# A change to a kernel

A Trainium2 kernel in raw Bass. Each change is traced through the code before it is run; then its result is given, and at the end why.

## The inputs

The reference program's inputs, by name, type and shape:

~~~text
x: float32 [4, 512, 128]
ctx_1024: float32 [4, 77, 128]
L0_xattn_Wq: float32 [128, 128]
L0_xattn_bq: float32 [128]
L0_xattn_Wk: float32 [128, 128]
L0_xattn_bk: float32 [128]
L0_xattn_Wv: float32 [128, 128]
L0_xattn_bv: float32 [128]
L0_xattn_Wo: float32 [128, 128]
L0_xattn_bo: float32 [128]
L0_ffn_w_router: float32 [8, 128]
L0_ffn_Wg: float32 [8, 256, 128]
L0_ffn_Wu: float32 [8, 256, 128]
L0_ffn_Wd: float32 [8, 128, 256]
L0_ffn_sg: float32 [256, 128]
L0_ffn_su: float32 [256, 128]
L0_ffn_sd: float32 [128, 256]
L1_attn_W_qkv: float32 [384, 128]
L1_xattn_ln_media_w: float32 [128]
L1_xattn_ln_media_b: float32 [128]
L1_xattn_ln_lat_w: float32 [128]
L1_xattn_ln_lat_b: float32 [128]
L1_xattn_Wq: float32 [128, 1024]
L1_xattn_bq: float32 [1024]
L1_xattn_Wkv: float32 [128, 2048]
L1_xattn_bkv: float32 [2048]
L1_xattn_Wout: float32 [1024, 128]
L1_xattn_bout: float32 [128]
L1_ffn_cn_w1: float32 [128, 128]
L1_ffn_cn_b1: float32 [128]
L1_ffn_cn_w2: float32 [128, 64]
L1_ffn_cn_b2: float32 [64]
L1_ffn_cn_w3: float32 [64, 32]
L1_ffn_cn_b3: float32 [32]
L1_ffn_cn_w4: float32 [32, 1]
L1_ffn_cn_b4: float32 [1]
L1_ffn_gc_w1: float32 [128, 64]
L1_ffn_gc_b1: float32 [64]
L1_ffn_gc_w2: float32 [64, 32]
L1_ffn_gc_b2: float32 [32]
L1_ffn_gc_w3: float32 [32, 1]
L1_ffn_gc_b3: float32 [1]
L1_ffn_adaptive_range: float32 [1]
~~~

## The kernel

This version passes the check below. Parts that the changes do not touch are left out, as marked.

~~~python
from contextlib import ExitStack
import concourse.bass as bass
from concourse import mybir
F32 = mybir.dt.float32
F32R = mybir.dt.float32r
U32 = mybir.dt.uint32
ACT = mybir.ActivationFunctionType
ALU = mybir.AluOpType
AX = mybir.AxisListType
P = 128
B, S, D = 4, 512, 128
NT = S // P
TILES = B * NT
CK = 77
NH = 16
DH = D // NH
DW = 64
INNER = NH * DW
NHP = NH // 2
PAIRS = B * NHP
KEYS = S + CK
KEYS_PAD = KEYS + 1
KB = (KEYS + P - 1) // P
E, HID = 8, 256
EXPERTS = E + 1
HB = HID // P
# ... lines 27 to 31 left out
LN_SCALE = 65536.0
SCALE_N = DH ** -0.5
SCALE_W = DW ** -0.5
D_NORMS = [("D", 0), ("D", 1), ("lat", 0), ("D", 2), ("lat", 1), ("D", 3), ("lat", 2), ("lat", 3)]
LN_KEYS = ([("A", b) for b in range(B)] + [("media", 0)] + [("B", b) for b in range(B)]
# ... lines 37 to 53 stand in the diff
    for c in range(CYCLES):
        for layer in range(4):
            t += [("cn", c, layer, b) for b in range(B)]
            if c == 0 and layer < 3:
# ... lines 58 to 72 stand in the diff
            if c == CYCLES - 1 and b >= 2:
                t += [("back", b - 2)]
            t += [("twist", c, b)]
    t += [("back", b) for b in range(B - 2, B)]
    return {key: n for n, key in enumerate(t)}
LA, LV = lane_a_tasks(), lane_v_tasks()
# ... lines 79 to 111 left out
def decoder(nc, x, ctx, wq0, bq0, wk0, bk0, wv0, bv0, wo0, bo0, w_router, w_g, w_u, w_d, s_g, s_u, s_d, w_qkv,
# ... lines 113 to 115 left out
    with es:
        def sb(name, shape, dt=F32):
            return es.enter_context(nc.sbuf_tensor(name, shape, dt))
        def sem(name):
            return es.enter_context(nc.semaphore(name))
        X_EVEN, X_ODD = sb("X_EVEN", [P, TILES, D]), sb("X_ODD", [P, TILES, D])
        XS = {"0": X_EVEN, "A": X_ODD, "B": X_EVEN, "C": X_ODD, "D": X_EVEN, "E": X_ODD}
        XT = sb("XT", [P, B, S])
        Y = sb("Y", [P, B, NT, D])
        BIG = sb("BIG", [P, 6656])
# ... lines 126 to 134 left out
        hmask = sb("hmask", [P, NH])
        hmask_s = sb("hmask_s", [P, NH])
        iota = sb("iota", [P, E])
        twist = sb("twist", [P, P])
        ctx_sb = sb("ctx_sb", [CK, B, D])
        wq0s, wk0s, wv0s, wo0s = (sb(n, [P, P]) for n in ("wq0s", "wk0s", "wv0s", "wo0s"))
        b0s = sb("b0s", [P, 3])
        bo0s = sb("bo0s", [P, D])
        wqkvT = sb("wqkvT", [P, 3, P])
        wrT = sb("wrT", [P, E])
        lnw = sb("lnw", [P, 4])
        wq1s = sb("wq1s", [P, INNER])
        wout1s = sb("wout1s", [P, INNER // P, D])
        b1s = sb("b1s", [P, 3, INNER // P])
        bout1s = sb("bout1s", [P, D])
        CB0, CB1 = bo0s, bout1s
        bv0b = sb("bv0b", [P, P])
# ... lines 152 to 160 left out
        v0x = sb("v0x", [CK, B, NH, DH + 1])
        mx0 = sb("mx0", [P, 2, NH])
        r0 = sb("r0", [P, 2, NH])
        lg = sb("lg", [P, B, NT, E])
        top = sb("top", [P, B, NT, E])
        topi = sb("topi", [P, B, NT, E], U32)
        topf = sb("topf", [P, B, NT, 2])
        dl = sb("dl", [P, B, NT])
        th0 = sb("th0", [P, B, NT])
        wtop = sb("wtop", [P, B, 2, NT])
        eq = sb("eq", [P, 2, NT, E])
        comb = sb("comb", [P, B, NT, E])
# ... lines 173 to 178 left out
        MEDT = sb("MEDT", [P, B, KEYS_PAD - S])
        QA = [[sb(f"QA{r}{h}", [P, S], F32R) for h in range(2)] for r in range(3)]
        KA = [[sb(f"KA{r}{h}", [P, KEYS_PAD], F32R) for h in range(2)] for r in range(3)]
        QB = [[sb(f"QB{r}{h}", [P, S], F32R) for h in range(2)] for r in range(3)]
# ... lines 183 to 188 left out
        VXA = sb("VXA", [P, 2, KB, NH, DW + 1])
        NW = HB * EXPERTS * D
        vflat = VXA[:].rearrange("p a j h d -> p (a j h d)")
        wgT, wuT, wdT = (vflat[:, NW * n:NW * n + NW].rearrange("p (k d) -> p k d", d=P) for n in range(3))
        DG = Y[:].rearrange("p b t d -> p b (t d)")
        RBv = BIG[:, 0:2048].rearrange("p (b n) -> p b n", b=B)
        EX = BIG[:, 2048:6144].rearrange("p (r t n) -> p r t n", r=2, t=NT)
        GX = REG[:, 0:1024].rearrange("p (r n) -> p r n", r=2)
# ... lines 197 to 204 stand in the diff
        SG = BIG[:, 0:2048].rearrange("p (r n) -> p r n", r=4)
        HX = BIG[:, 2048:5120].rearrange("p (r k n) -> p r k n", r=3, k=HB)
        QK = BIG[:, 0:4096].rearrange("p (b t n) -> p b t n", b=B, t=NT)
        VXv = REG[:, 2048:2048 + B * NT * (D + 1)].rearrange("p (b t n) -> p b t n", b=B, t=NT)
        KVB = BIG[:, 4096:4096 + B * (D + NH)].rearrange("p (b n) -> p b n", b=B)
        SSQ = BIG[:, 4672:4672 + B * 128].rearrange("p (b n) -> p b n", b=B)
        SQ = REG[:, 0:1024].rearrange("p (r t n) -> p r t n", r=2, t=2)
        QTD = XT
        LAT, LATT = Y, XT
        PX = BIG[:, 0:2048].rearrange("p (r n) -> p r n", r=4)
# ... lines 215 to 223 left out
        PS = es.enter_context(nc.psum_tensor("PS", [P, 8, 512], F32))
        def bank_a(n):
            return PS[:, 4 + n % 2, :]
        def bank_v(n):
            return PS[:, 6 + n % 2, :]
        x_in = [sem(f"x_in{b}") for b in range(B)]
        ctx_in, w0_in, moe_in, qkv_in, perc_in, cn_in, wkv_in = (sem(n) for n in ("ctx_in", "w0_in", "moe_in", "qkv_in", "perc_in", "cn_in", "wkv_in"))
        consts = sem("consts")
        a_full, a_free, v_full, v_free = (sem(n) for n in ("a_full", "a_free", "v_full", "v_free"))
        var_ready, rstd_ready, x_ready = sem("var_ready"), sem("rstd_ready"), sem("x_ready")
        dve_seq, act_seq = sem("dve_seq"), sem("act_seq")
# ... lines 235 to 241 stand in the diff
        qkv_ready, qk_copied, vx_ready, sqq_ready, ssq_ready, lnorm_ready, qkn_ready, kvb_ready = (
            sem(n) for n in ("qkv_ready", "qk_copied", "vx_ready", "sqq_ready", "ssq_ready", "lnorm_ready", "qkn_ready", "kvb_ready"))
        pj_full, pj_free, hi_ready, lo_ready = (sem(n) for n in ("pj_full", "pj_free", "hi_ready", "lo_ready"))
        mu_full, mu_free, cm_ready = (sem(n) for n in ("mu_full", "mu_free", "cm_ready"))
        c_in = [sem(f"c_in{r}") for r in range(3)]
        sw_ready, pw_ready, pv_ready, on_ready = (sem(n) for n in ("sw_ready", "pw_ready", "pv_ready", "on_ready"))
        gs_ready, coef_ready, state_ready, out_sem = (sem(n) for n in ("gs_ready", "coef_ready", "state_ready", "out_sem"))
        block = es.enter_context(nc.Block())
        N_W0, N_MOE, N_QKV, N_PERC, N_CN = 16 * 8, 16 * 6, 16 * 2, 16 * 10, 16 * 15
# ... lines 251 to 253 left out
        def xtile(k, b):
            return XS[k][:, NT * b:NT * b + NT, :]
        @block.sync
        def _(sp):
            for b in range(B):
                sp.dma_start(XS["0"][:, NT * b:NT * b + NT, :], x[b].rearrange("(t p) d -> p t d", p=P)).then_inc(x_in[b], 16)
            sp.dma_start(ctx_sb[:], ctx.rearrange("b k d -> k b d")).then_inc(ctx_in, 16)
            for dst, src in ((wq0s, wq0), (wk0s, wk0), (wv0s, wv0), (wo0s, wo0)):
                sp.dma_start(dst[:], src).then_inc(w0_in, 16)
            for n, src in enumerate((bq0, bk0, bv0)):
                sp.dma_start(b0s[:, n:n + 1], src.rearrange("(p a) -> p a", a=1)).then_inc(w0_in, 16)
            sp.dma_start(bo0s[:], bo0.partition_broadcast(P)).then_inc(w0_in, 16)
# ... lines 266 to 306 left out
        def _(pool):
# ... lines 308 to 326 left out
            for n, (fill, off) in enumerate(((1.0, -64), (-1.0, -64), (-1.0, 64), (1.0, 64))):
                cols = twist[:, 32 * n:32 * n + 32]
# ... lines 329 to 331 left out
            def settled(ins):
                setup[0] += 1
                ins.then_inc(bvb_ready, 1)
                pool.wait_ge(bvb_ready, setup[0])
# ... lines 336 to 339 left out
            def rstd(key):
                n = LN[key]
                rows = CK if key[0] == "media" else P
                pool.wait_ge(var_ready, n + 1)
                pool.tensor_tensor(rs[0:rows, n, :], ve[0:rows, n, :], half_neg[0:rows, 0:NT], ALU.pow).then_inc(rstd_ready, 1)
# ... lines 345 to 347 left out
            pool.wait_ge(w0_in, N_W0)
            settled(pool.tensor_copy(bv0b[:], b0s[:, 2:3].broadcast_to([P, P])))
# ... lines 350 to 353 left out
                    settled(pool.memset(KBt[r][h][lo:lo + DW, :].bitcast(F32), 0.0))
            for r in range(3):
                for h in range(2):
                    lo = DW * (1 - h)
                    settled(pool.memset(KBt[r][h][lo:lo + 1, :].bitcast(F32), 1.0))
# ... lines 359 to 371 stand in the diff
                rstd(key)
            pool.wait_ge(v_free, LV["cb1",] + 1)
            for b in range(B):
                pool.wait_ge(x_ready, LN["lat", b] + 1)
                pool.tensor_tensor(xtile("D", b), xtile("D", b), CB1[:].unsqueeze(1).broadcast_to([P, NT, D]), ALU.add).then_inc(xr_ready, 1)
            last_layers()
            for p in range(STEPS):
                if p % NHP == 1 and p > 1:
                    rstd(("E", p // NHP - 1))
# ... lines 381 to 384 left out
        def _(act):
            def evac(key, dst, rows=P, cols=512, func=ACT.Copy, shape=None, **kw):
                n = LA[key]
                act.wait_ge(a_full, n + 1)
                src = bank_a(n)[0:rows, 0:cols]
                if shape:
                    src = src.rearrange(shape[0], **shape[1])
                act.activation(dst, src, func, **kw).then_inc(a_free, 1)
            act.wait_ge(consts, N_CONST)
            for b in range(B):
                act.wait_ge(x_in[b], 16)
                for t in range(NT):
                    tt = NT * b + t
                    act.activation(BIG[:, 2048 + 128 * tt:2048 + 128 * tt + 128], XS["0"][:, tt, :], ACT.Square,
                                   accum_out=ss[:, tt:tt + 1]).then_inc(sq_ready, 1)
            for b in range(B):
# ... lines 401 to 420 stand in the diff
                    act.wait_ge(pv0_full, tt - 1)
                evac(("pT", tt, 0), PT0[:, tt % 2, 0:4, :].rearrange("p h n -> p (h n)"), rows=CK)
# ... lines 423 to 440 stand in the diff
            act.wait_ge(v_full, LV["down", B - 1, E] + 1)
            for b in range(B):
                for t in range(NT):
                    act.wait_ge(qkv_ready, NT * b + t + 1)
# ... lines 445 to 451 left out
            for b in range(B):
                act.wait_ge(ssq_ready, b + 1)
                act.activation(SSQ[:, b], SSQ[:, b], ACT.Ln, scale=LN_SCALE).then_inc(act_seq, 1)
            for b in range(B):
                act.wait_ge(act_seq, b + 1)
                act.activation(SSQ[:, b], SSQ[:, b], ACT.Exp, scale=-0.5, bias=lnb[:]).then_inc(lnorm_ready, 1)
            for b in range(B):
                act.wait_ge(qkn_ready, b + 1)
                qk = QK[:, b].rearrange("p t n -> p (t n)")
                act.activation(qk, qk, ACT.Exp).then_inc(act_seq, 1)
            for b in range(B):
                act.wait_ge(act_seq, B + b + 1)
                qk = QK[:, b].rearrange("p t n -> p (t n)")
                act.activation(qk, qk, ACT.Ln, bias=ones[:, 0:1]).then_inc(act_seq, 1)
# ... lines 466 to 470 left out
            def hi(key, h):
                kind, p = key
# ... lines 473 to 478 left out
                if kind == "Q":
                    dsts, width, bias = (QA[r][h][own, :], QB[r][h][own, :]), S, b1s[own, 0, hp:hp + 1]
                elif kind == "K":
                    dsts, width, bias = (KA[r][h][own, 0:S], KA[r][h][other, 0:S]), S, b1s[own, 1, hp:hp + 1]
                else:
                    dsts, width, bias = (KA[r][h][own, S:KEYS_PAD], KA[r][h][other, S:KEYS_PAD]), KEYS_PAD - S, b1s[own, 1, hp:hp + 1]
# ... lines 485 to 509 left out
            for c in range(CYCLES):
                for layer, (dst, func, scale, bias) in enumerate((
# ... lines 512 to 517 left out
                    if c == 0 and layer < 3:
                        gdst, rows, func, scale, bias = global_layers[layer]
                        evac(("gn", layer), gdst, rows=rows, cols=B, func=func, scale=scale, bias=bias)
        @block.vector
        def _(dve):
            count = [0]
            def link(ins):
                count[0] += 1
                ins.then_inc(dve_seq, 1)
                dve.wait_ge(dve_seq, count[0])
# ... lines 528 to 549 left out
            for b in range(B):
                dve.wait_ge(sq_ready, NT * (b + 1))
                cols = slice(NT * b, NT * b + NT)
                dve.tensor_scalar_max(ss[:, cols], ss[:, cols], 1e-37).then_inc(ss_ready, 1)
            for b in range(B):
                dve.wait_ge(rn_ready, b + 1)
                dve.tensor_tensor(DG[:, b, :].rearrange("p (t n) -> p t n", t=NT), ident[:].unsqueeze(1).broadcast_to([P, NT, P]),
                                  rn[:, NT * b:NT * b + NT].unsqueeze(2).broadcast_to([P, NT, P]), ALU.mult).then_inc(diag_ready, 1)
            def sims(b):
                for j in range(NT):
                    n = NT * b + j
                    dve.wait_ge(a_free, LA["rb", b] + 1)
                    link(dve.tensor_scalar(GX[:, n % 2, :], RBv[:, b, :], rn[:, n:n + 1], 1.0 / COS_EPS, ALU.mult, ALU.min))
                    dve.wait_ge(dots_ready, n + 1)
                    dve.wait_ge(sq_ready, TILES)
                    if b >= 2:
                        dve.wait_ge(v_full, LV["oA", b - 2] + 1)
                    dve.tensor_tensor(EX[:, b % 2, j, :], PS[:, j, :], GX[:, n % 2, :], ALU.mult).then_inc(sim_ready, 1)
            def out_a(b):
                n = LV["oA", b]
                cols = slice(NT * b, NT * b + NT)
                dve.wait_ge(exp_ready, NT * (b + 1))
                link(dve.reciprocal(rinv[:, cols], rsum[:, cols]))
                dve.wait_ge(v_full, n + 1)
                for t in range(NT):
                    ins = dve.scalar_tensor_tensor(Y[:, b, t, :], bank_v(n)[:, P * t:P * t + P], rinv[:, NT * b + t:NT * b + t + 1],
                                                   XS["0"][:, NT * b + t, :], ALU.mult, ALU.add)
                ins.then_inc(v_free, 1)
                dve.wait_ge(v_free, n + 1)
# ... lines 579 to 612 stand in the diff
                wide = PS[:, 0:2, 0:6 * CK].rearrange("p a (h k) -> p a h k", k=CK)
                rest = PS[:, 2, 0:4 * CK].rearrange("p (h k) -> p h k", k=CK)
                dve.tensor_reduce(mx0[:, r, 0:12].rearrange("p (a h) -> p a h", a=2), wide, AX.X, ALU.max)
                link(dve.tensor_reduce(mx0[:, r, 12:16], rest, AX.X, ALU.max))
                if tt >= 2:
                    dve.wait_ge(v_full, LV["pT", tt - 2, 3] + 1)
                    dve.wait_ge(a_full, LA["pT", tt - 2, 2] + 1)
                sm = SM[:, r, :].rearrange("p (h k) -> p h k", k=CK)
                dve.tensor_tensor(sm[:, 0:12, :].rearrange("p (a h) k -> p a h k", a=2), wide,
                                  mx0[:, r, 0:12].rearrange("p (a h) -> p a h", a=2).unsqueeze(3).broadcast_to([P, 2, 6, CK]), ALU.subtract)
                dve.tensor_tensor(sm[:, 12:16, :], rest, mx0[:, r, 12:16].unsqueeze(2).broadcast_to([P, 4, CK]),
                                  ALU.subtract).then_inc(s0_sub, 1)
            def y_b(b):
                n = LV["yB", b]
                dve.wait_ge(v_full, n + 1)
                dve.wait_ge(xr_ready, b + 1)
                dve.tensor_tensor(Y[:, b], bank_v(n).rearrange("p (t d) -> p t d", t=NT), xtile("A", b), ALU.add).then_inc(v_free, 1)
                dve.wait_ge(v_free, n + 1)
                norm_stats(("B", b), Y[:, b])
            def divide0(tt):
                b, t = divmod(tt, NT)
                dve.wait_ge(pv0_full, tt + 1)
                o = PS[:, 3, 0:NH * (DH + 1)].rearrange("p (h d) -> p h d", h=NH)
# ... lines 636 to 641 stand in the diff
                    max_sub(tt + 1)
                if tt % NT == 3 and tt > NT:
                    norm_apply(("B", tt // NT - 1), Y[:, tt // NT - 1], xtile("B", tt // NT - 1))
                if tt >= 2:
                    dve.wait_ge(pv0_full, tt - 1)
                for g in (1, 3):
                    n = LV["pT", tt, g]
                    dve.wait_ge(v_full, n + 1)
# ... lines 650 to 684 stand in the diff
                dve.wait_ge(u_ready, n + 1)
                if e_all >= 3:
                    dve.wait_ge(v_full, LV["down", (e_all - 3) // EXPERTS, (e_all - 3) % EXPERTS] + 1)
                dve.tensor_tensor(HX[:, e_all % 3, k, :], PS[:, 2 + n % 2, :], SG[:, n % 4, :], ALU.mult).then_inc(h_ready, 1)
            def accumulate(e_all):
                b, e = divmod(e_all, EXPERTS)
                n = LV["down", b, e]
                dve.wait_ge(v_full, n + 1)
                if e == E:
                    dve.tensor_tensor(Y[:, b], bank_v(n).rearrange("p (t d) -> p t d", t=NT), Y[:, b], ALU.add).then_inc(v_free, 1)
                else:
                    for t in range(NT):
                        ins = dve.scalar_tensor_tensor(Y[:, b, t, :], bank_v(n)[:, P * t:P * t + P], comb[:, b, t, e:e + 1],
                                                       XS["B"][:, NT * b + t, :] if e == 0 else Y[:, b, t, :], ALU.mult, ALU.add)
                    ins.then_inc(v_free, 1)
                dve.wait_ge(v_free, n + 1)
                if e == E:
                    norm(("C", b), Y[:, b], xtile("C", b))
            for k in range(HB):
                gate(k)
            for e_all in range(B * EXPERTS):
                if e_all + 1 < B * EXPERTS:
# ... lines 707 to 712 stand in the diff
                    dve.wait_ge(qk_copied, NT * b + t + 1)
                    dve.tensor_copy(VXv[:, b, t, 0:D], PS[:, t, 2 * D:3 * D]).then_inc(vx_ready, 1)
                dve.wait_ge(sqq_ready, 2 * b + 2)
                link(dve.tensor_reduce(SSQ[:, b], SQ.rearrange("p r t (h d) -> p (r t h) d", d=DH), AX.X, ALU.add))
                dve.tensor_scalar_max(SSQ[:, b], SSQ[:, b], L2_EPS ** 2).then_inc(ssq_ready, 1)
            for b in range(B):
                dve.wait_ge(lnorm_ready, b + 1)
                qk = QK[:, b].rearrange("p t (h d) -> p (t h) d", d=DH)
                dve.tensor_tensor(qk, qk, SSQ[:, b].unsqueeze(2).broadcast_to([P, NT * 2 * NH, DH]), ALU.mult).then_inc(qkn_ready, 1)
            for b in range(B):
                n = LV["kv", b]
                dve.wait_ge(v_full, n + 1)
# ... lines 725 to 727 left out
                dve.tensor_scalar_add(kse[:, b:b + 1], kv[:, D:D + 1], KSUM_EPS).then_inc(v_free, 1)
                dve.wait_ge(v_free, n + 1)
                dve.tensor_scalar_mul(KVB[:, b, D:D + NH], hmask[:], kse[:, b:b + 1]).then_inc(kvb_ready, 1)
            def out_d(b):
                for h in range(2):
                    n = LV["oD", b, h]
                    dve.wait_ge(v_full, n + 1)
# ... lines 735 to 737 left out
                    for t in range(2):
                        ins = dve.tensor_tensor(Y[:, b, 2 * h + t, :].rearrange("p (h d) -> p h d", h=NH),
# ... lines 740 to 743 left out
                link(dve.tensor_tensor(Y[:, b], Y[:, b], xtile("C", b), ALU.add))
            def apply_d(key):
                kind, b = key
                if kind == "D":
                    norm_apply(key, Y[:, b], xtile("D", b))
                else:
                    norm_apply(key, xtile("D", b), LAT[:, b])
            for i, key in enumerate(D_NORMS):
                kind, b = key
# ... lines 753 to 757 left out
                    norm_stats(key, xtile("D", b))
# ... lines 759 to 761 left out
            def lo(key, h):
                kind, p = key
# ... lines 764 to 767 left out
                if kind == "Q":
                    lead, dst, width, bias = QA[r][h][rows, :], QA[r][h][other, :], S, b1s[rows, 0, hp:hp + 1]
                elif kind == "K":
                    lead, dst, width, bias = KA[r][h][rows, 0:S], KBt[r][h][rows, 0:S], S, b1s[rows, 1, hp:hp + 1]
                else:
                    width = KEYS_PAD - S
                    lead, dst, bias = KA[r][h][rows, S:KEYS_PAD], KBt[r][h][rows, S:KEYS_PAD], b1s[rows, 1, hp:hp + 1]
                ins = dve.scalar_tensor_tensor(dst, PS[rows, 6 + n % 2, 0:width], bias, lead.bitcast(F32), ALU.add, ALU.subtract)
# ... lines 776 to 791 left out
            def task(key):
                kind = key[0]
# ... lines 794 to 805 left out
                    dve.tensor_tensor(Y[:, b], PS[:, 6 + n % 2, :].rearrange("p (t d) -> p t d", t=NT), xtile("D", b), ALU.add).then_inc(pj_free, 1)
                    dve.wait_ge(pj_free, n + 1)
                    norm(("E", b), Y[:, b], xtile("E", b))
# ... lines 809 to 869 left out
                dve.tensor_tensor(Y[:, b], bank_v(n).rearrange("p (t d) -> p t d", t=NT), xtile("E", b), ALU.add).then_inc(v_free, 1)
# ... lines 871 to 889 left out
        def _(pe):
            def lane_a(key, emit):
                n = LA[key]
                if n >= 2:
                    pe.wait_ge(a_free, n - 1)
                emit(bank_a(n)).then_inc(a_full, 1)
            def lane_v(key, emit):
                n = LV[key]
                if n >= 2:
                    pe.wait_ge(v_free, n - 1)
                emit(bank_v(n)).then_inc(v_full, 1)
            def mm(dst, lhsT, rhs, start=True, stop=True, **kw):
                return pe.matmul(dst, lhsT, rhs, start=start, stop=stop, **kw)
            def transposes(srcs, rows=P):
                def emit(bank):
                    for n, src in enumerate(srcs):
                        ins = pe.transpose(bank[0:src.shape[1], rows * n:rows * n + rows], src, ident[0:rows, 0:rows])
                    return ins
                return emit
            def tiles_of(x3):
                return [x3[:, t, :] for t in range(NT)]
# ... lines 911 to 913 left out
                lane_a(("xT", "A", b), transposes(tiles_of(xtile("0", b))))
            def dots(b):
                pe.wait_ge(diag_ready, b + 1)
                lane_a(("rb", b), lambda bank: mm(bank, ones[:], DG[:, b, :]))
                pe.wait_ge(a_free, LA["xT", "A", b] + 1)
                for j in range(NT):
                    if b:
                        pe.wait_ge(sim_ready, NT * (b - 1) + j + 1)
                    mm(PS[:, j, :], XT[:, b, P * j:P * j + P], XT[:, b, :]).then_inc(dots_ready, 1)
            def out_a(b):
                pe.wait_ge(exp_ready, NT * (b + 1))
                def emit(bank):
                    for i in range(NT):
                        for j in range(NT):
                            ins = mm(bank[:, P * i:P * i + P], EX[:, b % 2, j, P * i:P * i + P], XS["0"][:, NT * b + j, :],
# ... lines 929 to 969 stand in the diff
                    ins = mm(PS[:, n, 0:hn * CK], QT0[:, b, P * t:P * t + P], KBD[:, b, h0:h0 + hn, :].rearrange("p h k -> p (h k)"))
                ins.then_inc(s0_ready, 1)
            def turn0(tt):
                pe.wait_ge(p0_ready, tt + 1)
                sm = SM[:, tt % 2, :].rearrange("p (h k) -> p h k", k=CK)
                for g in range(4):
                    lane = lane_a if g % 2 == 0 else lane_v
                    lane(("pT", tt, g), transposes([sm[:, 4 * g + i, :] for i in range(4)]))
            def weigh0(tt):
                b = tt // NT
                pe.wait_ge(a_free, LA["pT", tt, 2] + 1)
                pe.wait_ge(v_free, LV["pT", tt, 3] + 1)
                if tt:
                    pe.wait_ge(pv0_free, tt)
                for h in range(NH):
                    ins = mm(PS[:, 3, (DH + 1) * h:(DH + 1) * (h + 1)], PT0[:, tt % 2, h, :], v0x[:, b, h, :])
                ins.then_inc(pv0_full, 1)
            def c_t(b):
                pe.wait_ge(pv0_free, NT * b + NT)
                lane_a(("cT", b), transposes([C0[:, b, t, :] for t in range(NT)]))
            def y_b(b):
                pe.wait_ge(a_free, LA["cT", b] + 1)
                def emit(bank):
                    for t in range(NT):
# ... lines 994 to 999 stand in the diff
                    scores0(tt + 1)
# ... lines 1001 to 1025 stand in the diff
                    n = HB * e_all + k
                    if n >= 2:
                        pe.wait_ge(silu_ready, n - 1)
                    mm(PS[:, n % 2, :], wgT[:, HB * e + k, :], XT[:, b, :]).then_inc(g_ready, 1)
                    if n >= 2:
                        pe.wait_ge(h_ready, n - 1)
                    mm(PS[:, 2 + n % 2, :], wuT[:, HB * e + k, :], XT[:, b, :]).then_inc(u_ready, 1)
            def down(e_all):
                b, e = divmod(e_all, EXPERTS)
                pe.wait_ge(h_ready, HB * (e_all + 1))
                def emit(bank):
                    for t in range(NT):
                        for k in range(HB):
                            ins = mm(bank[:, P * t:P * t + P], HX[:, e_all % 3, k, P * t:P * t + P], wdT[:, HB * e + k, :],
# ... lines 1040 to 1050 stand in the diff
                lane_a(("xT", "D", b), transposes(tiles_of(xtile("C", b))))
            for b in range(B):
                pe.wait_ge(a_free, LA["xT", "D", b] + 1)
                for t in range(NT):
                    if b:
                        pe.wait_ge(vx_ready, NT * (b - 1) + t + 1)
                    mm(PS[:, t, 0:3 * D], XT[:, b, P * t:P * t + P], wqkvT[:].rearrange("p k n -> p (k n)")).then_inc(qkv_ready, 1)
# ... lines 1058 to 1065 left out
            for b in range(B):
                pe.wait_ge(a_free, LA["qT", b] + 1)
                pe.wait_ge(kvb_ready, b + 1)
                for h in range(2):
                    def emit(bank):
                        for t in range(2):
                            tt = 2 * h + t
                            ins = mm(bank[:, (D + NH) * t:(D + NH) * (t + 1)], QTD[:, b, P * tt:P * tt + P], KVB[:, b, :])
                        return ins
                    lane_v(("oD", b, h), emit)
            for b in range(B):
                pe.wait_ge(x_ready, LN["lat", b] + 1)
# ... lines 1078 to 1125 left out
            def task(key):
# ... lines 1127 to 1129 left out
                bank = PS[:, 6 + n % 2, :]
                kind = key[0]
# ... lines 1132 to 1186 left out
                lane_a(("xT", "F", b), transposes(tiles_of(xtile("E", b))))
# ... lines 1188 to 1245 left out
~~~

## The check

Each version is built for the chip and then run in the instruction-level simulator with its race detector on. The run must end, and the outputs must be finite and agree with the reference within bounds. A version can fail by a data race, a semaphore race, a deadlock, NaN or inf, wrong values, a read of memory that it has not written, or a refusal by the build. The simulator fills memory that was never written with NaN and refuses most reads of bytes that still belong to an earlier tile. The race detector takes semaphore waits and drains, with what follows from them, as order. Queue order serves between TensorE's matmuls and transposes, except in the row-tile case below; on another engine it does not order a compute instruction's write after an earlier compute instruction's read, whatever the distance. It also counts as data races, when nothing orders them, two engines on one PSUM bank and 32-partition quadrant, reads included; two matmuls from different row tiles of one tiling mode into one bank and quadrant; and two Pool instructions in which different Q7 cores both read or both write the same 16 partitions, the cores being counted from each operand's start partition. A wait on an engine's compute instruction covers its earlier compute instructions. Most reads of SBUF or PSUM bytes last written under another tensor's name are refused, padding included.

## Change 1, to the kernel above

~~~diff
--- before.py
+++ after.py
@@ -37,17 +37,30 @@
            + [("C", b) for b in range(B)] + D_NORMS
            + [("E", b) for b in range(B)] + [("F", b) for b in range(B)])
 LN = {key: n for n, key in enumerate(LN_KEYS)}
+def between0(tt):
+    b, t = divmod(tt, NT)
+    work = []
+    if t == 1 and b:
+        work += [("cT", b - 1)]
+    if t == 1 and b + 1 < B:
+        work += [("q", b + 1)]
+    if t == 2 and b:
+        work += [("y", b - 1)]
+    if tt == 3:
+        work += [("media", 0)]
+    if t == 0 and b >= 2:
+        work += [("route", b - 2)]
+    return work
+LAST_ROUTER = 3
+BIAS_ROW = 5
 def lane_a_tasks():
     t = [("xT", "A", b) for b in range(B)] + [("rb", b) for b in range(B)]
-    t += [("ctxT",), ("mediaT",)]
-    for b in range(B):
-        t += [("xT", "B", b), ("qT0", b)]
+    t += [("ctxT",), ("xT", "B", 0), ("qT0", 0)]
     for tt in range(TILES):
         t += [("pT", tt, 0), ("pT", tt, 2)]
-        if tt % NT == 1 and tt > NT:
-            t += [("cT", tt // NT - 1)]
-    t += [("cT", B - 1)]
-    t += [("xT", "C", b) for b in range(B)]
+        for kind, b in between0(tt):
+            t += {"cT": [("cT", b)], "q": [("xT", "B", b), ("qT0", b)], "media": [("mediaT",)], "route": [("xT", "C", b)]}.get(kind, [])
+    t += [("xT", "C", B - 2), ("cT", B - 1), ("xT", "C", B - 1)]
     t += [("xT", "D", b) for b in range(B)] + [("qT", b) for b in range(B)]
     t += [("latT", b) for b in range(B)]
     t += [("xT", "F", b) for b in range(B)]
@@ -58,15 +71,18 @@
                 t += [("gn", layer)]
     return {key: n for n, key in enumerate(t)}
 def lane_v_tasks():
-    t = [("oA", b) for b in range(B)]
-    t += [("k0",), ("v0",), ("cb0",), ("cb1",)]
+    t = [("oA", 0), ("oA", 1), ("k0",), ("v0",), ("cb0",), ("oA", 2), ("oA", 3)]
     for tt in range(TILES):
         t += [("pT", tt, 1), ("pT", tt, 3)]
-        if tt % NT == 2 and tt > NT:
-            t += [("yB", tt // NT - 1)]
-    t += [("yB", B - 1)]
-    t += [("router", b) for b in range(B)]
-    t += [("down", b, e) for b in range(B) for e in range(EXPERTS)]
+        for kind, b in between0(tt):
+            t += {"y": [("yB", b)], "route": [("router", b)]}.get(kind, [])
+    t += [("router", B - 2), ("yB", B - 1)]
+    for e_all in range(B * EXPERTS):
+        t += [("down", e_all // EXPERTS, e_all % EXPERTS)]
+        if e_all == LAST_ROUTER:
+            t += [("router", B - 1)]
+        if e_all == BIAS_ROW:
+            t += [("cb1",)]
     t += [("kv", b) for b in range(B)] + [("oD", b, h) for b in range(B) for h in range(2)]
     for c in range(CYCLES):
         for b in range(B):
@@ -197,8 +213,8 @@
         SM = BIG[:, 0:2 * NH * CK].rearrange("p (r n) -> p r n", r=2)
         PT0 = BIG[0:CK, 2560:2560 + 2 * NH * P].rearrange("p (r h n) -> p r h n", r=2, h=NH)
         QT0 = vflat[:, 3 * NW:3 * NW + 2048].rearrange("p (b n) -> p b n", b=B)
-        ctxT, k0T = (vflat[:, 3 * NW + n:3 * NW + n + B * CK].rearrange("p (b k) -> p b k", b=B) for n in (2432, 2432 + B * CK))
-        ctxn = BIG[0:CK, 2560:2560 + B * D].rearrange("p (b d) -> p b d", b=B)
+        ctxT, k0T = (vflat[:, 3 * NW + n:3 * NW + n + B * CK].rearrange("p (b k) -> p b k", b=B) for n in (2048, 2048 + B * CK))
+        ctxn = vflat[0:CK, 3 * NW + 2048 + 2 * B * CK:3 * NW + 2048 + 2 * B * CK + B * D].rearrange("p (b d) -> p b d", b=B)
         KBD = REG[:, 0:B * NH * CK].rearrange("p (b h k) -> p b h k", b=B, h=NH)
         bv1b = REG[:, 0:NHP * P].rearrange("p (c n) -> p c n", c=NHP)
         C0, C0T = Y, XT
@@ -235,7 +251,7 @@
         sq_ready, ss_ready, rn_ready, diag_ready = (sem(n) for n in ("sq_ready", "ss_ready", "rn_ready", "diag_ready"))
         dots_ready, sim_ready, exp_ready = sem("dots_ready"), sem("sim_ready"), sem("exp_ready")
         xr_ready = sem("xr_ready")
-        kbd_ready, bvb_ready = sem("kbd_ready"), sem("bvb_ready")
+        kbd_ready, kbd_more, bv1_ready, bvb_ready = (sem(n) for n in ("kbd_ready", "kbd_more", "bv1_ready", "bvb_ready"))
         s0_ready, s0_sub, p0_ready, pv0_full, pv0_free = (sem(n) for n in ("s0_ready", "s0_sub", "p0_ready", "pv0_full", "pv0_free"))
         dl_ready, th_ready = sem("dl_ready"), sem("th_ready")
         g_ready, u_ready, silu_ready, h_ready = (sem(n) for n in ("g_ready", "u_ready", "silu_ready", "h_ready"))
@@ -359,13 +375,22 @@
             for b in range(B):
                 rstd(("A", b))
             rstd(("media", 0))
+            pool.wait_ge(v_free, LV["k0",] + 1)
+            for b in range(1, B):
+                pool.tensor_tensor(KBD[:, b], k0T[:, b, :].unsqueeze(1).broadcast_to([P, NH, CK]),
+                                   hmask[:].unsqueeze(2).broadcast_to([P, NH, CK]), ALU.mult).then_inc(kbd_more, 1)
             pool.wait_ge(v_free, LV["cb0",] + 1)
-            for b in range(B):
+            def residual0(b):
                 pool.wait_ge(a_full, LA["xT", "B", b] + 1)
                 pool.tensor_tensor(xtile("A", b), xtile("A", b), CB0[:].unsqueeze(1).broadcast_to([P, NT, D]), ALU.add).then_inc(xr_ready, 1)
-            for stage in "BC":
-                for b in range(B):
-                    rstd((stage, b))
+            for b in range(B - 1):
+                residual0(b)
+            for b in range(B):
+                rstd(("B", b))
+                if b == 0:
+                    residual0(B - 1)
+            for b in range(B):
+                rstd(("C", b))
             pool.wait_ge(v_full, LV["down", B - 1, E] + 1)
             settled(pool.memset(VXA[:, :, :, :, DW:DW + 1], 1.0))
             for key in D_NORMS:
@@ -401,20 +426,22 @@
                 evac(("xT", "A", b), XT[:, b, :])
             for b in range(B):
                 evac(("rb", b), RBv[:, b, :])
+                if b == B - 1:
+                    evac(("ctxT",), ctxT[:].rearrange("p b k -> p (b k)"), cols=B * CK)
                 for j in range(NT):
                     act.wait_ge(sim_ready, NT * b + j + 1)
                     act.activation(EX[:, b % 2, j, :], EX[:, b % 2, j, :], ACT.Exp,
                                    accum_out=rsum[:, NT * b + j:NT * b + j + 1]).then_inc(exp_ready, 1)
-            evac(("ctxT",), ctxT[:].rearrange("p b k -> p (b k)"), cols=B * CK)
-            act.wait_ge(perc_in, N_PERC)
-            evac(("mediaT",), MEDT[:, :, 0:CK], cols=B * CK, shape=("p (b k) -> p b k", {"k": CK}),
-                 func=ACT.Identity, scale=lnw[:, 0:1], bias=lnw[:, 1:2])
-            for b in range(B):
+            def queries0(b):
                 evac(("xT", "B", b), XT[:, b, :])
                 evac(("qT0", b), QT0[:, b, :], func=ACT.Identity, bias=b0s[:, 0:1])
             def exp0(tt):
                 act.wait_ge(s0_sub, tt + 1)
                 act.activation(SM[:, tt % 2, :], SM[:, tt % 2, :], ACT.Exp, scale=SCALE_N).then_inc(p0_ready, 1)
+            def exp_top(b):
+                act.wait_ge(dl_ready, b + 1)
+                act.activation(th0[:, b, :], dl[:, b, :], ACT.Exp).then_inc(th_ready, 1)
+            queries0(0)
             exp0(0)
             for tt in range(TILES):
                 if tt >= 2:
@@ -423,18 +450,31 @@
                 evac(("pT", tt, 2), PT0[:, tt % 2, 8:12, :].rearrange("p h n -> p (h n)"), rows=CK)
                 if tt + 1 < TILES:
                     exp0(tt + 1)
-                if tt % NT == 1 and tt > NT:
-                    evac(("cT", tt // NT - 1), C0T[:, tt // NT - 1, :])
+                for kind, b in between0(tt):
+                    if kind == "cT":
+                        evac(("cT", b), C0T[:, b, :])
+                    elif kind == "q":
+                        queries0(b)
+                    elif kind == "media":
+                        act.wait_ge(perc_in, N_PERC)
+                        evac(("mediaT",), MEDT[:, :, 0:CK], cols=B * CK, shape=("p (b k) -> p b k", {"k": CK}),
+                             func=ACT.Identity, scale=lnw[:, 0:1], bias=lnw[:, 1:2])
+                    elif kind == "route":
+                        evac(("xT", "C", b), XT[:, b, :])
+                for kind, b in between0(tt - 1):
+                    if kind == "route":
+                        exp_top(b)
+            evac(("xT", "C", B - 2), XT[:, B - 2, :])
             evac(("cT", B - 1), C0T[:, B - 1, :])
-            for b in range(B):
-                evac(("xT", "C", b), XT[:, b, :])
-                act.wait_ge(dl_ready, b + 1)
-                act.activation(th0[:, b, :], dl[:, b, :], ACT.Tanh, scale=0.5).then_inc(th_ready, 1)
+            exp_top(B - 2)
             for n in range(B * EXPERTS * HB):
                 act.wait_ge(g_ready, n + 1)
                 if n >= 4:
                     act.wait_ge(h_ready, n - 3)
                 act.activation(SG[:, n % 4, :], PS[:, n % 2, :], ACT.Silu).then_inc(silu_ready, 1)
+                if n == HB * (LAST_ROUTER + 2) - 1:
+                    evac(("xT", "C", B - 1), XT[:, B - 1, :])
+                    exp_top(B - 1)
             for b in range(B):
                 evac(("xT", "D", b), XT[:, b, :])
             act.wait_ge(h_ready, B * EXPERTS * HB)
@@ -579,34 +619,32 @@
                 link(dve.tensor_tensor(Y[:, b], Y[:, b], xtile("0", b), ALU.add))
                 norm_stats(("A", b), Y[:, b])
             sims(0)
+            def context0():
+                n = LV["k0",]
+                dve.wait_ge(v_full, n + 1)
+                dve.wait_ge(w0_in, N_W0)
+                dve.tensor_scalar_add(k0T[:].rearrange("p b k -> p (b k)"), bank_v(n)[:, 0:B * CK], b0s[:, 1:2]).then_inc(v_free, 1)
+                dve.wait_ge(v_free, n + 1)
+                dve.tensor_tensor(KBD[:, 0], k0T[:, 0, :].unsqueeze(1).broadcast_to([P, NH, CK]),
+                                  hmask[:].unsqueeze(2).broadcast_to([P, NH, CK]), ALU.mult).then_inc(kbd_ready, 1)
+                n = LV["v0",]
+                dve.wait_ge(v_full, n + 1)
+                dve.tensor_copy(v0x[:, :, :, 0:DH], bank_v(n)[0:CK, :].rearrange("p (b h d) -> p b h d", b=B, h=NH)).then_inc(v_free, 1)
+                n = LV["cb0",]
+                dve.wait_ge(v_full, n + 1)
+                dve.tensor_tensor(CB0[:], bank_v(n)[:, 0:D], bo0s[:], ALU.add).then_inc(v_free, 1)
             for b in range(B):
                 if b + 1 < B:
                     sims(b + 1)
                 if b:
                     norm_apply(("A", b - 1), Y[:, b - 1], xtile("A", b - 1))
+                if b == 2:
+                    context0()
                 out_a(b)
             dve.wait_ge(ctx_in, 16)
             norm_stats(("media", 0), ctx_sb, rows=CK)
             norm_apply(("A", B - 1), Y[:, B - 1], xtile("A", B - 1))
             norm_apply(("media", 0), ctx_sb, ctxn, rows=CK)
-            n = LV["k0",]
-            dve.wait_ge(v_full, n + 1)
-            dve.wait_ge(w0_in, N_W0)
-            dve.tensor_scalar_add(k0T[:].rearrange("p b k -> p (b k)"), bank_v(n)[:, 0:B * CK], b0s[:, 1:2]).then_inc(v_free, 1)
-            n = LV["v0",]
-            dve.wait_ge(v_full, n + 1)
-            dve.tensor_copy(v0x[:, :, :, 0:DH], bank_v(n)[0:CK, :].rearrange("p (b h d) -> p b h d", b=B, h=NH)).then_inc(v_free, 1)
-            n = LV["cb0",]
-            dve.wait_ge(v_full, n + 1)
-            dve.tensor_tensor(CB0[:], bank_v(n)[:, 0:D], bo0s[:], ALU.add).then_inc(v_free, 1)
-            dve.wait_ge(perc_in, N_PERC)
-            dve.tensor_copy(bv1b, b1s[:, 2, :].unsqueeze(2).broadcast_to([P, NHP, P])).then_inc(kbd_ready, 1)
-            n = LV["cb1",]
-            dve.wait_ge(v_full, n + 1)
-            dve.tensor_tensor(CB1[:], bank_v(n)[:, 0:D], bout1s[:], ALU.add).then_inc(v_free, 1)
-            for b in range(B):
-                dve.tensor_tensor(KBD[:, b], k0T[:, b, :].unsqueeze(1).broadcast_to([P, NH, CK]),
-                                  hmask[:].unsqueeze(2).broadcast_to([P, NH, CK]), ALU.mult).then_inc(kbd_ready, 1)
             def max_sub(tt):
                 r = tt % 2
                 dve.wait_ge(s0_ready, tt + 1)
@@ -636,6 +674,32 @@
                 link(dve.reciprocal(r0[:, tt % 2, :], o[:, :, DH]))
                 dve.tensor_tensor(C0[:, b, t, :].rearrange("p (h d) -> p h d", h=NH), o[:, :, 0:DH],
                                   r0[:, tt % 2, :].unsqueeze(2).broadcast_to([P, NH, DH]), ALU.mult).then_inc(pv0_free, 1)
+            def route(b):
+                n = LV["router", b]
+                dve.wait_ge(v_full, n + 1)
+                dve.tensor_copy(lg[:, b].rearrange("p t e -> p (t e)"), bank_v(n)[:, 0:NT * E]).then_inc(v_free, 1)
+                dve.wait_ge(v_free, n + 1)
+                for t in range(NT):
+                    ins = dve.max(top[:, b, t, :], lg[:, b, t, :])
+                link(ins)
+                dve.tensor_tensor(dl[:, b, :], top[:, b, :, 1], top[:, b, :, 0], ALU.subtract).then_inc(dl_ready, 1)
+                for t in range(NT):
+                    ins = dve.max_index(topi[:, b, t, :], top[:, b, t, :], lg[:, b, t, :])
+                link(ins)
+                link(dve.tensor_copy(topf[:, b], topi[:, b, :, 0:2]))
+            def combine(b):
+                dve.wait_ge(th_ready, b + 1)
+                link(dve.tensor_scalar_add(wtop[:, b, 0, :], th0[:, b, :], 1.0))
+                link(dve.reciprocal(wtop[:, b, 0, :], wtop[:, b, 0, :]))
+                dve.tensor_tensor(wtop[:, b, 1, :], th0[:, b, :], wtop[:, b, 0, :], ALU.mult)
+                for i in range(2):
+                    ins = dve.tensor_tensor(eq[:, i], iota[:].unsqueeze(1).broadcast_to([P, NT, E]),
+                                            topf[:, b, :, i].unsqueeze(2).broadcast_to([P, NT, E]), ALU.is_equal)
+                link(ins)
+                for i in range(2):
+                    ins = dve.tensor_tensor(eq[:, i], eq[:, i], wtop[:, b, i, :].unsqueeze(2).broadcast_to([P, NT, E]), ALU.mult)
+                link(ins)
+                link(dve.tensor_tensor(comb[:, b], eq[:, 0], eq[:, 1], ALU.add))
             max_sub(0)
             for tt in range(TILES):
                 if tt + 1 < TILES:
@@ -650,35 +714,19 @@
                     dve.tensor_copy(PT0[:, tt % 2, 4 * g:4 * g + 4, :].rearrange("p h n -> p (h n)"), bank_v(n)[0:CK, :]).then_inc(v_free, 1)
                 if tt:
                     divide0(tt - 1)
-                if tt % NT == 2 and tt > NT:
-                    y_b(tt // NT - 1)
+                for kind, b in between0(tt):
+                    if kind == "y":
+                        y_b(b)
+                    elif kind == "route":
+                        route(b)
+                for kind, b in between0(tt - 1):
+                    if kind == "route":
+                        combine(b)
             divide0(TILES - 1)
+            route(B - 2)
             y_b(B - 1)
+            combine(B - 2)
             norm_apply(("B", B - 1), Y[:, B - 1], xtile("B", B - 1))
-            for b in range(B):
-                n = LV["router", b]
-                dve.wait_ge(v_full, n + 1)
-                dve.tensor_copy(lg[:, b].rearrange("p t e -> p (t e)"), bank_v(n)[:, 0:NT * E]).then_inc(v_free, 1)
-                dve.wait_ge(v_free, n + 1)
-                for t in range(NT):
-                    ins = dve.max(top[:, b, t, :], lg[:, b, t, :])
-                link(ins)
-                dve.tensor_tensor(dl[:, b, :], top[:, b, :, 1], top[:, b, :, 0], ALU.subtract).then_inc(dl_ready, 1)
-                for t in range(NT):
-                    ins = dve.max_index(topi[:, b, t, :], top[:, b, t, :], lg[:, b, t, :])
-                link(ins)
-                link(dve.tensor_copy(topf[:, b], topi[:, b, :, 0:2]))
-                dve.wait_ge(th_ready, b + 1)
-                dve.tensor_scalar(wtop[:, b, 0, :], th0[:, b, :], -0.5, 0.5, ALU.mult, ALU.add)
-                dve.tensor_scalar(wtop[:, b, 1, :], th0[:, b, :], 0.5, 0.5, ALU.mult, ALU.add)
-                for i in range(2):
-                    ins = dve.tensor_tensor(eq[:, i], iota[:].unsqueeze(1).broadcast_to([P, NT, E]),
-                                            topf[:, b, :, i].unsqueeze(2).broadcast_to([P, NT, E]), ALU.is_equal)
-                link(ins)
-                for i in range(2):
-                    ins = dve.tensor_tensor(eq[:, i], eq[:, i], wtop[:, b, i, :].unsqueeze(2).broadcast_to([P, NT, E]), ALU.mult)
-                link(ins)
-                link(dve.tensor_tensor(comb[:, b], eq[:, 0], eq[:, 1], ALU.add))
             def gate(n):
                 e_all, k = divmod(n, HB)
                 dve.wait_ge(silu_ready, n + 1)
@@ -707,6 +755,16 @@
                     for k in range(HB):
                         gate(HB * (e_all + 1) + k)
                 accumulate(e_all)
+                if e_all == 0:
+                    dve.wait_ge(perc_in, N_PERC)
+                    dve.tensor_copy(bv1b, b1s[:, 2, :].unsqueeze(2).broadcast_to([P, NHP, P])).then_inc(bv1_ready, 1)
+                if e_all == LAST_ROUTER:
+                    route(B - 1)
+                    combine(B - 1)
+                if e_all == BIAS_ROW:
+                    n = LV["cb1",]
+                    dve.wait_ge(v_full, n + 1)
+                    dve.tensor_tensor(CB1[:], bank_v(n)[:, 0:D], bout1s[:], ALU.add).then_inc(v_free, 1)
             dve.memset(VXv[:, :, :, D:D + 1], 1.0)
             for b in range(B):
                 for t in range(NT):
@@ -929,41 +987,48 @@
                                      start=j == 0, stop=j == NT - 1)
                     return ins
                 lane_v(("oA", b), emit)
+            def context0():
+                pe.wait_ge(ctx_in, 16)
+                lane_a(("ctxT",), transposes([ctx_sb[:, b, :] for b in range(B)], rows=CK))
+                pe.wait_ge(a_free, LA["ctxT",] + 1)
+                pe.wait_ge(w0_in, N_W0)
+                lane_v(("k0",), lambda bank: mm(bank[:, 0:B * CK], wk0s[:], ctxT[:].rearrange("p b k -> p (b k)")))
+                def v0(bank):
+                    for b in range(B):
+                        ins = mm(bank[0:CK, D * b:D * b + D], ctxT[:, b, :], wv0s[:])
+                    return ins
+                lane_v(("v0",), v0)
+                pe.wait_ge(bvb_ready, 1)
+                lane_v(("cb0",), lambda bank: mm(bank[:, 0:D], bv0b[:], wo0s[:]))
             dots(0)
             for b in range(B):
                 if b + 1 < B:
                     dots(b + 1)
+                if b == 2:
+                    context0()
                 out_a(b)
-            pe.wait_ge(ctx_in, 16)
-            lane_a(("ctxT",), transposes([ctx_sb[:, b, :] for b in range(B)], rows=CK))
-            pe.wait_ge(a_free, LA["ctxT",] + 1)
-            pe.wait_ge(w0_in, N_W0)
-            lane_v(("k0",), lambda bank: mm(bank[:, 0:B * CK], wk0s[:], ctxT[:].rearrange("p b k -> p (b k)")))
-            def v0(bank):
-                for b in range(B):
-                    ins = mm(bank[0:CK, D * b:D * b + D], ctxT[:, b, :], wv0s[:])
-                return ins
-            lane_v(("v0",), v0)
-            pe.wait_ge(bvb_ready, 1)
-            lane_v(("cb0",), lambda bank: mm(bank[:, 0:D], bv0b[:], wo0s[:]))
-            pe.wait_ge(perc_in, N_PERC)
-            pe.wait_ge(kbd_ready, 1)
-            def cb1(bank):
-                for c in range(NHP):
-                    ins = mm(bank[:, 0:D], bv1b[:, c, :], wout1s[:, c, :], start=c == 0, stop=c == NHP - 1)
-                return ins
-            lane_v(("cb1",), cb1)
-            pe.wait_ge(x_ready, LN["media", 0] + 1)
-            lane_a(("mediaT",), transposes([ctxn[:, b, :] for b in range(B)], rows=CK))
-            for b in range(B):
+            def queries0(b):
                 pe.wait_ge(x_ready, LN["A", b] + 1)
                 lane_a(("xT", "B", b), transposes(tiles_of(xtile("A", b))))
                 pe.wait_ge(a_free, LA["xT", "B", b] + 1)
                 lane_a(("qT0", b), lambda bank: mm(bank, wq0s[:], XT[:, b, :]))
+            def route(b):
+                pe.wait_ge(x_ready, LN["B", b] + 1)
+                lane_a(("xT", "C", b), transposes(tiles_of(xtile("B", b))))
+                pe.wait_ge(a_free, LA["xT", "C", b] + 1)
+                pe.wait_ge(qkv_in, N_QKV)
+                def router(bank):
+                    for t in range(NT):
+                        ins = mm(bank[:, E * t:E * t + E], XT[:, b, P * t:P * t + P], wrT[:])
+                    return ins
+                lane_v(("router", b), router)
             def scores0(tt):
                 b, t = divmod(tt, NT)
                 pe.wait_ge(a_free, LA["qT0", b] + 1)
-                pe.wait_ge(kbd_ready, b + 2)
+                if b == 0:
+                    pe.wait_ge(kbd_ready, 1)
+                else:
+                    pe.wait_ge(kbd_more, b)
                 if tt:
                     pe.wait_ge(s0_sub, tt)
                 for n, (h0, hn) in enumerate(((0, 6), (6, 6), (12, 4))):
@@ -994,6 +1059,7 @@
                         ins = mm(bank[:, P * t:P * t + P], C0T[:, b, P * t:P * t + P], wo0s[:])
                     return ins
                 lane_v(("yB", b), emit)
+            queries0(0)
             scores0(0)
             for tt in range(TILES):
                 if tt + 1 < TILES:
@@ -1001,25 +1067,22 @@
                 turn0(tt)
                 if tt:
                     weigh0(tt - 1)
-                if tt % NT == 1 and tt > NT:
-                    c_t(tt // NT - 1)
-                if tt % NT == 2 and tt > NT:
-                    y_b(tt // NT - 1)
+                for kind, b in between0(tt):
+                    if kind == "cT":
+                        c_t(b)
+                    elif kind == "q":
+                        queries0(b)
+                    elif kind == "y":
+                        y_b(b)
+                    elif kind == "media":
+                        pe.wait_ge(x_ready, LN["media", 0] + 1)
+                        lane_a(("mediaT",), transposes([ctxn[:, b, :] for b in range(B)], rows=CK))
+                    elif kind == "route":
+                        route(b)
             weigh0(TILES - 1)
+            route(B - 2)
             c_t(B - 1)
             pe.wait_ge(moe_in, N_MOE)
-            pe.wait_ge(qkv_in, N_QKV)
-            y_b(B - 1)
-            for b in range(B):
-                pe.wait_ge(x_ready, LN["B", b] + 1)
-                lane_a(("xT", "C", b), transposes(tiles_of(xtile("B", b))))
-                pe.wait_ge(a_free, LA["xT", "C", b] + 1)
-                def router(bank):
-                    for t in range(NT):
-                        ins = mm(bank[:, E * t:E * t + E], XT[:, b, P * t:P * t + P], wrT[:])
-                    return ins
-                lane_v(("router", b), router)
-            pe.wait_ge(s0_sub, TILES)
             def up(e_all):
                 b, e = divmod(e_all, EXPERTS)
                 for k in range(HB):
@@ -1040,11 +1103,25 @@
                                      start=k == 0, stop=k == HB - 1)
                     return ins
                 lane_v(("down", b, e), emit)
+            def bias_row():
+                pe.wait_ge(bv1_ready, 1)
+                pe.wait_ge(perc_in, N_PERC)
+                def emit(bank):
+                    for c in range(NHP):
+                        ins = mm(bank[:, 0:D], bv1b[:, c, :], wout1s[:, c, :], start=c == 0, stop=c == NHP - 1)
+                    return ins
+                lane_v(("cb1",), emit)
+            pe.wait_ge(s0_sub, TILES)
             up(0)
+            y_b(B - 1)
             for e_all in range(B * EXPERTS):
                 if e_all + 1 < B * EXPERTS:
                     up(e_all + 1)
                 down(e_all)
+                if e_all == LAST_ROUTER:
+                    route(B - 1)
+                if e_all == BIAS_ROW:
+                    bias_row()
             pe.wait_ge(silu_ready, B * EXPERTS * HB)
             for b in range(B):
                 pe.wait_ge(x_ready, LN["C", b] + 1)
~~~

### Trace

1. Diff by hunk.
 - `between0`, task lists: new order of lanes A (banks 4/5) and V (6/7).
 - Views: `ctxT`, `k0T`, `ctxn` move inside VXA.
 - Semaphores: `kbd_more`, `bv1_ready` added.
 - Pool: KBD[1..3] and `residual0` regrouped with rstd.
 - ACT: ctxT evac inside the `rb` loop; queries, media and route per tile; Tanh becomes Exp; last router after silu n=9.
 - DVE: `context0` before `out_a(2)`; `route`/`combine` split; bv1b after expert 0, CB1 after expert 5.
 - PE: the same rearrangement; `up(0)` before `y_b(3)`.

2. Space in VXA. A row has 2·5·16·65 = 10400 floats. NW = 2304, so weights take 0:6912 and QT0 6912:8960. ctxT takes 8960:9268, k0T 9268:9576, ctxn 9576:10088. All are disjoint and inside, under one tensor name.

3. Lane V at the start. LV gives oA0=0, oA1=1, k0=2, v0=3, cb0=4, oA2=5, oA3=6. PE issues out_a(0), out_a(1), dots(3), context0, out_a(2), out_a(3). DVE frees oA0, oA1, then k0, v0, cb0 in `if b == 2: context0()`, then oA2, oA3. The orders agree. cb0 needs v_free ≥ 3, which is k0's release and does not need cb0.

4. Lane A at the start. ACT evacuates rb3, then ctxT, before the exps of block 3. Could ctxT wait on those exps? PE's dots(3) needs sim_ready up to 12, which is sims(2), and out_a(1) needs exp_ready 8. ctxT needs only ctx_in and older a_free, so ACT is not blocked by itself.

5. KBD[:,0] is REG 0:1232 and GX is REG 0:1024, last read by sims(3) on the same DVE. Queue order would not cover that write after read. Between them stands `dve.wait_ge(v_free, n + 1)` on the k0T add; a wait on that instruction covers the earlier GX reads. KBD[1..3] on Pool starts at 1232 and waits `v_free, LV["k0",] + 1`, so k0T is complete. hmask on Pool: the awaited `settled` copy of bv0b comes after the set-up.

6. scores0(0) reuses banks 0 to 2, which sims(3) reads on DVE. It waits `kbd_ready, 1`, incremented after those reads. scores0(4) waits kbd_more 1 and scores0(12) waits 3; Pool increments three times. Pool reaches them after rstd(media), whose statistics precede the DVE tile loop.

7. SM (BIG 0:2464) overlaps EX slot 0. max_sub(0) follows out_a(3)'s v_full wait, which covers PE's read in oA2. PT0 on ACT follows a_full of pT, later than oA3. ctxn no longer shares bytes with PT0, so mediaT at tt=3 reads it undisturbed.

8. Tile loop. between0: tt=1 q1; tt=3 media; tt=5 cT0,q2; tt=6 y0; tt=8 route 0; tt=9 cT1,q3; tt=10 y1; tt=12 route 1; tt=13 cT2; tt=14 y2. All three engines walk this list after their pT work; `between0(-1)` has t=3 and yields nothing. scores0(4), issued at tt=3, needs qT0 1 from tt=1. scores0(8) at tt=7 needs q2 from tt=5. scores0(12) at tt=11 needs q3 from tt=9.

9. Pool against DVE: can rstd(B0) be held up? residual0(2) waits for xT B 2, issued at PE tt=5; DVE needs B0 only at tt=7. residual0(3) waits for tt=9 and stands before rstd(B1), needed at tt=11. y_b(b) gets xr_ready b+1 in time. The in-place add follows a_full of the transposes that read tile A.

10. XT rows: xT B, cT and xT C share row b. For b=0: xT B before the loop, cT at tt=5, yB reads at tt=6, xT C writes at tt=8 after its own a_full, which follows yB on PE. x_ready for B0 comes at DVE tt=7. B1 is the same at tt=11/12, B2 at tt=15 before route(2).

11. exp_top(0) runs at ACT tt=9 after cT1 and q3; DVE combine(0) waits for it at the end of tt=9. cT1 needs pv0_free 8, from divide0(7) at DVE tt=8; q3 needs x_ready of A3. Neither needs combine(0), so there is no cycle.

12. Values: dl = second minus first logit, th0 = exp(dl) ≤ 1. `wtop0 = 1/(1+th0)` and `wtop1 = th0·wtop0` are the two softmax weights, equal to the former tanh form. The add and the in-place reciprocal are linked; wtop1 is covered by the link on eq before it is read. The last link of combine protects eq for the next b. The Trainium skill's ScalarE page gives Exp an error budget of hundreds of ULP, relative size about 1e-5.

13. Tail. PE: weigh0(15), route(2), c_t(3), moe_in, s0_sub 16, up(0), y_b(3). Could up(0) hit bank 3 under divide0(15)? c_t(3) waits pv0_free 16, which closes it; banks 0 to 2 close with s0_sub 16. SG over SM: ACT waits g_ready, later than PE's last SM transposes. HX over PT0: DVE waits u_ready, later than weigh0(15). DVE frees router 2, then yB 3, as in LV. up(0) has no ring waits, so y_b(3) is reached while DVE is still before gate(0).

14. Expert 3: PE does up(4) (n=8,9), down(3), route(3). ACT after silu n=9 evacuates xT C 3. up(4) needs silu_ready 8 and h_ready 8; silu 9 needs h_ready 6. DVE runs gates 8 and 9, accumulate(3), route(3), combine(3). XT row 3 was last read by y_b(3), earlier on PE; comb[3] is first used at e_all=27. LV places router 3 after down 3.

15. bv1b over KBD[:,0]: DVE writes after down 0's v_full, so all scores are read. PE waits bv1_ready in bias_row after down 5, and DVE frees cb1 after accumulate(5). perc_in precedes the bout1s read on DVE. Pool's later cb1 wait uses the recomputed index.

16. Removed waits. qkv_in moved into `route` before wrT is read; w0_in stays in context0 before wk0s and, later in PE order, wq0s; perc_in stands before lnw on ACT and wout1s on PE. Pool's VXA memset over k0T, which Pool itself read, is ordered by kbd_more → PE → v_full of the last down. norm_apply internals and set-up lines are left out.

17. Weighing: no cycle, unordered pair or early read was found. The riskiest access is KBD[:,0] over GX, closed by `dve.wait_ge(v_free, n + 1)`. The forecast is that the version passes, with the hidden lines as the remaining doubt.

Verdict before the run: it passes the check (chance of passing: 86 in 100).

### Result

The version passed the check.

## Why change 1 passed

A near version deadlocked:

~~~text
DeadlockException: Deadlock detected!
simulate(): machine quiescent with 46 timeline(s) still parked — deadlock:
  core 0 I-100: parked on SemWait { wait: SyncWait { sync_type: semaphore, id: 133, ant_name: Some("s0_ready"), wait_mode: sem_ge_imm, wait_value: Some(16), wait_reg: None }, receive_overhead_ns: 0 }
  core 0 I-3001: parked on SemWait { wait: SyncWait { sync_type: semaphore, id: 117, ant_name: Some("rstd_ready"), wait_mode: sem_ge_imm, wait_value: Some(6), wait_reg: None }, receive_overhead_ns: 7 }
[cut]
~~~

From that version to this one:

~~~diff
--- before.py
+++ after.py
@@ -381,10 +381,15 @@
                                    hmask[:].unsqueeze(2).broadcast_to([P, NH, CK]), ALU.mult).then_inc(kbd_more, 1)
             pool.wait_ge(v_free, LV["cb0",] + 1)
-            for b in range(B):
+            def residual0(b):
                 pool.wait_ge(a_full, LA["xT", "B", b] + 1)
                 pool.tensor_tensor(xtile("A", b), xtile("A", b), CB0[:].unsqueeze(1).broadcast_to([P, NT, D]), ALU.add).then_inc(xr_ready, 1)
-            for stage in "BC":
-                for b in range(B):
-                    rstd((stage, b))
+            for b in range(B - 1):
+                residual0(b)
+            for b in range(B):
+                rstd(("B", b))
+                if b == 0:
+                    residual0(B - 1)
+            for b in range(B):
+                rstd(("C", b))
             pool.wait_ge(v_full, LV["down", B - 1, E] + 1)
             settled(pool.memset(VXA[:, :, :, :, DW:DW + 1], 1.0))
~~~

The easiest place to break is Pool's order around `residual0(B - 1)`.

The near version ran all four residual additions before any `rstd(("B", b))`. The fourth waits for `a_full` of `("xT", "B", 3)`, which PE issues in `between0(9)`. By `LN`, A takes 0 to 3, media 4 and B0 5, so the message's `rstd_ready` wait of 6 (I-3001) is the wait for B0's rstd. It is likely inside `norm_apply`, whose body is left out and which DVE calls at tt=7.

That call stands before DVE's evacuations of `("pT", 7, 1)` and `("pT", 7, 3)`. At tt=8 PE needs `v_free` from `("pT", 7, 1)` to write `("pT", 8, 1)`, so it never reaches tt=9. The cycle is DVE to Pool to PE to DVE. The printed message does not name the PE and Pool links; they follow from the code.

In the passing version `if b == 0:` places `residual0(B - 1)` after `rstd(("B", 0))`. DVE passes tt=7, PE reaches tt=9, and `rstd(("B", 1))` is due only at tt=11. The deciding rule comes from the code: a wait holds back everything later on its engine.

The printed lines do not show which instruction I-100, waiting for `s0_ready` 16, is.

The trace in hindsight. Step 9 decided it: it asked whether Pool could hold up `rstd(B0)`, and placed `residual0(2)` at tt=5, `residual0(3)` at tt=9, and the needs at tt=7 and tt=11. Those figures recount correctly. It did not write out PE's dependence on DVE at tt=8, the link that would close the cycle. Step 17 named KBD over GX as riskiest; step 5's wait does close that, but the near version broke at step 9's place. The set-up of `hmask` (step 5) and the bodies of `norm_stats` and `norm_apply` (step 16) rested on left-out lines; the pass settles those doubts for this simulator run. A chip run is not run.

To carry over. When work is interleaved across in-order engines, check for each engine's new order whether an early wait on a later trip stands in front of an increment that another engine needs on an earlier trip, and follow the bank releases round to see whether the cycle closes.
